# Graph attention layer with pre-layernorm, sparse neighbour lists and dense fallback

A Trainium2 kernel in raw Bass, and a series of changes to it. Each change is traced through the code, then its result is given.

Each engine runs its own stream, and explicit semaphore waits order them. Two loops over `G` groups of four tiles first put the neighbour rows and the `x` rows through small tanh networks, filling a DRAM `table`, while the vector engine searches the adjacency and the scalar engine sums it. A software pipeline then runs one `step` per tile: step t scores tile t+1, transposes the gathered columns of t+2, lists the entries of t+4, and mixes and writes the result of t. Most of its semaphores start at `R` or 1, so `through(t)` or `group_through(g)` means that the tile or group is done. Before the steps from `SEARCH` on, a comparison of counts with sums and a test of the slots against `E` set `flag`, and a dense path recomputes the right half when the lists were incomplete.

## The inputs

The reference program's inputs, by name, type and shape:

~~~text
x: float32 [4096, 256]
adj: int32 [4096, 4096]
L0_gnn_neigh: float32 [4096, 256]
L0_gnn_Wx1: float32 [256, 32]
L0_gnn_bx1: float32 [32]
L0_gnn_Wx2: float32 [32, 32]
L0_gnn_bx2: float32 [32]
L0_gnn_Wn1: float32 [256, 32]
L0_gnn_bn1: float32 [32]
L0_gnn_Wn2: float32 [32, 32]
L0_gnn_bn2: float32 [32]
L0_gnn_Wv: float32 [256, 128]
L0_gnn_bv: float32 [128]
L0_gnn_Wfx: float32 [256, 128]
L0_gnn_bfx: float32 [128]
~~~

## The kernel

This version passes the check below. Parts that the changes do not touch are left out, as marked.

~~~python
import concourse.bass as bass
from concourse import mybir
from contextlib import ExitStack
def preln_gnn(nc, x, adj, neigh, Wx1, bx1, Wx2, bx2, Wn1, bn1, Wn2, bn2, Wv, bv, Wfx, bfx, out):
    f32, bf16, f16, i32, u32 = (mybir.dt.float32, mybir.dt.bfloat16, mybir.dt.float16, mybir.dt.int32,
                                mybir.dt.uint32)
    ALU = mybir.AluOpType
    ACT = mybir.ActivationFunctionType
    AX = mybir.AxisListType
    P = 128
    N, D = x.shape
    M = neigh.shape[0]
    H = Wx1.shape[1]
    DO = Wv.shape[1]
    KD = D // P
    R = 4
    G = N // (P * R)
    NT = N // P
    GW = P * R
    TW = DO + H
    MC = M // P
    Q = M // 512
    BIG = float(2 ** 100)
    EPS = 1e-5
    NQ = 4
    QW = M // NQ
    QP = QW + 8
    S = NQ * 8
    SS = S + 1
    C = 5
    E = C * P
    NONE = 8192
# ... lines 33 to 39 left out
    with ctx:
        def sb(name, shape, dt=f32):
            return ctx.enter_context(nc.sbuf_tensor(name, shape, dt))
        def sem(name):
            return ctx.enter_context(nc.semaphore(name))
        table = nc.dram_tensor("table", (M + 1, TW), f32).ap()
# ... lines 46 to 114 left out
        counts = sb("counts", [P, NT])
        sums = sb("sums", [P, NT])
        slots = sb("slots", [P, NT])
        bad = sb("bad", [P, 2, NT])
# ... lines 119 to 121 left out
        L = adjt[2][:].rearrange("p q w -> p (q w)")[:, 0:M].bitcast(f32)
        masked = adjt[3][:].rearrange("p q w -> p (q w)")[:, 0:M // 2].bitcast(bf16)
        naT = shared[0:H, :]
        V = xright
# ... lines 126 to 128 left out
        PT = [rowsT[1][:, k, :] for k in range(2)]
# ... lines 130 to 136 left out
        bankA = ctx.enter_context(nc.psum_tensor("bankA", [P, 1024], f32))
        bankB = ctx.enter_context(nc.psum_tensor("bankB", [P, 1024], f32))
        bankC = ctx.enter_context(nc.psum_tensor("bankC", [P, 1024], f32))
        bankD = ctx.enter_context(nc.psum_tensor("bankD", [P, 512], f32))
        bankF = ctx.enter_context(nc.psum_tensor("bankF", [P, 512], f32))
# ... lines 142 to 156 left out
        NVC = 8 + R
        NWL = 12
# ... lines 159 to 193 left out
        scanned = sem("scanned")
        spare_valid = sem("spare_valid")
        spare_cum = sem("spare_cum")
        total_ready = sem("total_ready")
# ... lines 198 to 204 left out
        picked = sem("picked")
        entries_copied = sem("entries_copied")
        hits_summed = sem("hits_summed")
        index_ready = sem("index_ready")
        gathered = [sem(f"gathered{r}") for r in range(R)]
        xat_ready = [sem(f"xat_ready{r}") for r in range(R)]
        colsT_made = sem("colsT_made")
        colsT_copied = sem("colsT_copied")
        scored = sem("scored")
        neg_ready = sem("neg_ready")
        leaky_ready = sem("leaky_ready")
        nmax_ready = sem("nmax_ready")
        exp_ready = sem("exp_ready")
        probT_made = sem("probT_made")
        probT_copied = sem("probT_copied")
        summed_up = sem("summed_up")
        sinv_ready = sem("sinv_ready")
# ... lines 222 to 245 left out
        pe_gate, dve_gate, pool_gate = sem("pe_gate"), sem("dve_gate"), sem("pool_gate")
        def ahead(g, r):
            return g + r // R, r % R
        def through(t):
            return t + 1 + R
        def group_through(g):
            return g + 2
        def group_exists(g):
            return not isinstance(g, int) or 0 <= g < G
        SEARCH = 3 * G
        PER_STEP = -(-2 * R * NQ // (SEARCH // 2 - 1))
        def quarters(k):
            return range(min(PER_STEP * k, 2 * R * NQ), min(PER_STEP * (k + 1), 2 * R * NQ))
        def group(g):
            return slice(R * g, R * (g + 1)) if isinstance(g, int) else bass.ds(R * g, R)
        def column(t):
            return slice(t, t + 1) if isinstance(t, int) else bass.ds(t, 1)
        def step_of(step, first, last):
            for t in range(first, last + 1):
                step(t // R, t % R)
        def exists(g, r):
            return not isinstance(g, int) or 0 <= R * g + r < NT
        block = ctx.enter_context(nc.Block())
        @block.sync
        def _(sp):
            def load(dst, src):
                sp.dma_start(dst, src).then_inc(weights_loaded, 16)
            for s, a, b_, c, d_ in (("n", Wn1, Wn2, Wv, bn1), ("x", Wx1, Wx2, Wfx, bx1)):
                load(w1[s][:], a.rearrange("(k p) h -> p k h", p=P))
                load(w2[s][:], b_)
                load(ww[s][:], c.rearrange("(k p) h -> p k h", p=P))
                load(b1[s][:], d_.rearrange("(h a) -> h a", a=1))
            load(b2x[:], bx2.rearrange("(h a) -> h a", a=1))
            load(b2n[:], bn2.partition_broadcast(P))
            load(bvb[:], bv.partition_broadcast(P))
            load(bfb[:], bfx.partition_broadcast(P))
            for r in range(R):
                sp.dma_start(adjt[r][:, :, 0:QW], adj_q[0, :, r]).then_inc(adj_loaded[r], 16)
            def adj_loads(g):
                for r in range(R):
                    t = R * g + r
                    sp.wait_ge(quarter_found, NQ * (t + 1))
                    sp.wait_ge(adj_summed, 2 * (t + 1) + 1)
                    sp.dma_start(adjt[r][:, :, 0:QW], adj_q[g + 1, :, r]).then_inc(adj_loaded[r], 16)
            with sp.Fori(0, 2) as g:
                adj_loads(g)
            with sp.Fori(0, G) as g:
                sp.dma_start(xright[:, bass.ds(R * g, R), :], x_v[g, :, :, DO:D]).then_inc(xright_loaded, 16)
            with sp.Fori(2, G - 1) as g:
                adj_loads(g)
            with sp.Fori(0, G) as g:
                sp.wait_ge(result_ready, through(R * g + R - 1))
                sp.dma_start(out_v[g, :, :, DO:D], xright[:, bass.ds(R * g, R), :]).then_inc(result_stored, 16)
            sp.wait_ge(result_stored, 16 * G)
            sp.wait_ge(flag_ready, 1)
            incomplete = sp.value_load(flag[0:1, 0:1], min_val=0, max_val=1)
            with sp.If(incomplete != 0):
                for b in range(2):
                    sp.wait_ge(xs.stored[b], 16 * (G // 2 + 1))
                sp.dma_start(V[:], tab_r[:, :, 0:DO]).then_inc(d_table, 16)
                sp.dma_start(na, tab_r[:, :, DO:TW]).then_inc(d_table, 16)
                for r in range(2):
                    sp.dma_start(d_adjt[r], adj_v[0, :, r, :]).then_inc(d_adj[r], 16)
                def dense_loads(g, last):
                    sp.wait_ge(d_right, R * g + 1)
                    sp.dma_start(xres[:], x_v[g, :, :, DO:D]).then_inc(d_xres, 16)
                    for r in range(2, R):
                        sp.wait_ge(d_mask, R * g + r - 1)
                        sp.dma_start(d_adjt[r % 2], adj_v[g, :, r, :]).then_inc(d_adj[r % 2], 16)
                    for r in range(0 if last else 2):
                        sp.wait_ge(d_mask, R * g + r + 3)
                        sp.dma_start(d_adjt[r], adj_v[g + 1, :, r, :]).then_inc(d_adj[r], 16)
                with sp.Fori(0, G - 1) as g:
                    dense_loads(g, False)
                dense_loads(G - 1, True)
# ... lines 321 to 324 left out
            def fill(t, v):
                nc.gpsimd.memset(t, v).then_inc(filled, 1)
                nfilled[0] += 1
# ... lines 328 to 333 left out
            def select(m, op, fill_, base, mult=1, step=-1, n=P):
                pool.wait_ge(filled, nfilled[0])
                nc.gpsimd.affine_select(out=m, in_=m, compare_op=op, fill=fill_, base=base,
                                        pattern=[[step, n]], channel_multiplier=mult).then_inc(filled, 1)
                nfilled[0] += 1
# ... lines 339 to 363 left out
            def reload(j, b, src, loaded):
                pool.wait_ge(nb.transposed, 2 * (j + 1))
                pool.dma_start(rows[b][:], src).then_inc(loaded, 16)
            def add_values(j, b):
                pool.wait_ge(nb.wide_copied, j + 2)
                pool.wait_ge(vsum_added, j + 2)
                nc.gpsimd.tensor_tensor(vsum[:], vsum[:], tab[b][:, :, 0:DO], ALU.add).then_inc(vsum_added, 1)
            def rstds(j):
                pool.wait_ge(var_ready, R * (j + 1))
                pool.wait_ge(shift_ready, j + 1)
                pool.sem_inc(pool_gate, 1)
                nc.gpsimd.tensor_scalar(vareps[:], meanvar[:, :, 1], EPS, None, ALU.add).then_inc(vareps_ready, 1)
                pool.wait_ge(vareps_ready, j + 1)
                pool.wait_ge(h_ready, R * j + 1)
                nc.gpsimd.tensor_tensor(rstd[:], vareps[:], halfneg[:], ALU.pow).then_inc(rstd_ready, 1)
# ... lines 379 to 389 left out
            def biases(j, b, it):
                pool.wait_ge(xs.rows_loaded[b], 16 * (it + 1))
                pool.wait_ge(xs.wide_copied, j + 1)
                nc.gpsimd.tensor_tensor(xbias[:], rows[b][:, :, 0:DO],
                                        bfb[:].unsqueeze(1).to_broadcast([P, R, DO]),
                                        ALU.add).then_inc(xbias_ready, 1)
# ... lines 396 to 421 left out
        def _(pe):
            def transposes(sd, j, src):
                for k, copied in enumerate((sd.T0_copied, sd.T1_copied)):
                    pe.wait_ge(copied, j + 1)
                    for r in range(R):
                        last = nc.tensor.transpose(psT[k][:, r * P:(r + 1) * P], src[:, r, k * P:(k + 1) * P], ident[:])
                    last.then_inc(sd.transposed, 1)
# ... lines 429 to 436 left out
            def wide(sd, j, b):
                pe.wait_ge(sd.wide_copied, j + 1)
                for r in range(R):
                    for k in range(KD):
                        last = nc.tensor.matmul(psW[b][:, r * DO:(r + 1) * DO], rowsT[b][:, k, r * P:(r + 1) * P],
                                                ww[sd.name][:, k, :], start=k == 0, stop=k == KD - 1)
                last.then_inc(sd.wide, 1)
# ... lines 444 to 451 left out
            def second_x(j, b):
                pe.wait_ge(xs.tanh_ready, j + 2)
                pe.wait_ge(xs.second_copied, j + 1)
                pe.sem_inc(pe_gate, 1)
                nc.tensor.matmul(psS[b][0:H, :], w2["x"][:], tanhT[:], start=True, stop=True).then_inc(xs.second, 1)
# ... lines 457 to 460 left out
            def neigh_group(j, b, nxt, last):
                hidden(nb, j, b)
                if not last:
                    pe.wait_ge(nb.rows_loaded[1 - b], nxt)
                    transposes(nb, j + 1, rows[1 - b])
                wide(nb, j, b)
                second_n(j, b)
# ... lines 468 to 481 left out
            def x_group(j, b, last):
                hidden(xs, j, b)
                if not last:
                    pe.wait_ge(h_ready, R * (j + 2) + 1)
                    transposes(xs, j + 1, hgrp)
                wide(xs, j, b)
                second_x(j, b)
# ... lines 489 to 496 left out
            def ends(g):
                pe.wait_ge(total_ready, group_through(g))
                pe.wait_ge(hits_summed, C * through(R * g - 1))
                pe.sem_inc(pe_gate, 1)
                nc.tensor.matmul(psStart, before[:], total[:], start=True, stop=True)
                nc.tensor.matmul(psEnd, upto[:], total[:], start=True, stop=True).then_inc(ends_ready, 1)
            def diff(g):
                pe.wait_ge(places_ready, group_through(g))
                pe.wait_ge(result_ready, through(R * (g - 1) - 1))
                pe.sem_inc(pe_gate, 1)
                nc.tensor.matmul(psDiff, nextdiff[:], places[:, group(g), :], start=True, stop=True).then_inc(diff_made, 1)
            def pick(g, r):
                t = R * g + r
                pe.wait_ge(passed_ready, through(t))
                pe.wait_ge(diffs_copied, group_through(g))
                pe.wait_ge(hits_summed, C * through(t - 1))
                for c in range(C):
# ... lines 514 to 517 left out
            def turn_cols(g, r):
                t = R * g + r
                pe.wait_ge(gathered[r], 16 * C * (g + 1))
                pe.wait_ge(colsT_copied, through(t - 1))
                for c in range(C):
                    last = nc.tensor.transpose(bankA[0:H, c * P:(c + 1) * P], cols[r][:, c, DO:TW], ident[:])
                last.then_inc(colsT_made, 1)
            def scores(g, r):
                t = R * g + r
                pe.wait_ge(colsT_copied, through(t))
                pe.wait_ge(xat_ready[r], 16 * (g + 1))
                pe.wait_ge(leaky_ready, through(t - 1))
# ... lines 530 to 534 left out
            def turn_probs(g, r):
                t = R * g + r
                pe.wait_ge(exp_ready, through(t))
                pe.wait_ge(probT_copied, through(t - 1))
                for c in range(C):
                    last = nc.tensor.transpose(psProbT[:, c * P:(c + 1) * P], prob[r % 2][:, c * P:(c + 1) * P], ident[:])
                last.then_inc(probT_made, 1)
            def mix(g, r):
                t = R * g + r
                pe.wait_ge(probT_copied, through(t))
                pe.wait_ge(result_ready, through(t - 1))
                if r == 0:
                    pe.wait_ge(diffs_copied, group_through(g))
                for c in range(C):
                    last = nc.tensor.matmul(psOut, probT[:, c * P:(c + 1) * P], cols[r][:, c, 0:DO],
                                            start=c == 0, stop=c == C - 1)
                last.then_inc(summed_up, 1)
            def step(g, r):
                t1, t2, t4 = ahead(g, r + 1), ahead(g, r + 2), ahead(g, r + 4)
                if r == 0 and group_exists(g + 1):
                    diff(g + 1)
                if exists(*t1):
                    scores(*t1)
                if exists(*t4):
                    pick(*t4)
                if exists(g, r):
                    turn_probs(g, r)
                if exists(*t2):
                    turn_cols(*t2)
                if r == 3 and group_exists(g + 2):
                    ends(g + 2)
                if exists(g, r):
                    mix(g, r)
            for s in (picked, colsT_made, scored, probT_made, summed_up):
# ... lines 569 to 572 left out
            with pe.Fori(0, 2) as it:
                for k in range(SEARCH // 2):
                    step(*ahead(SEARCH // 2 // R * it, k))
            pe.wait_ge(result_ready, through(SEARCH - 1))
            pe.wait_ge(check_step, 3)
            nc.tensor.matmul(psCheck, onesf[:], slots[:], start=True, stop=True).then_inc(check_sum, 1)
            pe.wait_ge(check_step, 6)
            nc.tensor.matmul(psCheck[:, 0:1], onesf[:], badsum[:], start=True, stop=True).then_inc(check_sum, 1)
            pe.wait_ge(flag_ready, 1)
            step_of(step, SEARCH, NT - 1)
            pe.wait_ge(flag_ready, 1)
            incomplete = pe.value_load(flag[0:1, 0:1], min_val=0, max_val=1)
            with pe.If(incomplete != 0):
                pe.wait_ge(result_ready, through(NT - 1))
                pe.wait_ge(d_table, 32)
                for q in range(Q):
                    if q >= 2:
                        pe.wait_ge(d_naT_copied, q - 1)
                    for c in range(4):
                        last = nc.tensor.transpose(dbank[q % 2][0:H, c * P:(c + 1) * P], na[:, 4 * q + c, :], ident[:])
                    last.then_inc(d_naT, 1)
                pe.wait_ge(d_naT_copied, Q)
                with pe.Fori(0, G) as g:
                    pe.wait_ge(d_xag, g + 1)
                    for r in range(R):
                        t = R * g + r
                        pe.wait_ge(d_mask, t + 1)
                        for q in range(Q):
                            pe.wait_ge(d_leaky, Q * t + q + 1)
                            nc.tensor.matmul(dbank[q % 2], identb[:], masked[:, q * 512:(q + 1) * 512], start=True, stop=False)
                            nc.tensor.matmul(dbank[q % 2], xag[:, r * P:(r + 1) * P], naT[:, q * 512:(q + 1) * 512],
                                             start=False, stop=True).then_inc(d_score, 1)
                        def weights_T(u):
                            pe.wait_ge(d_pt[u % 2], (Q // 2) * t + u // 2 + 1)
                            for c in range(4):
                                last = nc.tensor.transpose(dbank[2 + u % 2][:, c * P:(c + 1) * P],
                                                           L[:, (4 * u + c) * P:(4 * u + c + 1) * P], ident[:])
                            last.then_inc(d_xpose, 1)
                        pe.wait_ge(d_exp, t + 1)
                        pe.wait_ge(d_right, t + 1)
                        weights_T(0)
                        for u in range(Q):
                            if u + 1 < Q:
                                weights_T(u + 1)
                            pe.wait_ge(d_pt[u % 2], (Q // 2) * t + u // 2 + 2)
                            for c in range(4):
                                last = nc.tensor.matmul(dbank[4][:, 0:DO], PT[u % 2][:, c * P:(c + 1) * P], V[:, 4 * u + c, :],
                                                        start=(u == 0 and c == 0), stop=(u == Q - 1 and c == 3))
                        last.then_inc(d_agg, 1)
        @block.scalar
        def _(act):
            for s in (nb.T0_copied, nb.tanh_ready, xs.T0_copied, xs.tanh_ready, xs.second_copied, h_ready):
                act.sem_inc(s, 1)
            for s in (entries_copied, colsT_copied, neg_ready, exp_ready, probT_copied):
                act.sem_inc(s, R)
            for b in range(2):
                act.sem_inc(nb.stored[b], 16)
                act.sem_inc(xs.stored[b], 16)
            act.wait_ge(weights_loaded, 16 * NWL)
            def add_up(g, r, half):
                if half == 0:
                    act.wait_ge(adj_loaded[r], 16 * (g + 1))
                act.wait_ge(adj_summed, 2 * (R * g + r) + half + 1)
                nc.scalar.activation(sink[:], adjt[r][:, 2 * half:2 * half + 2, 0:QW], ACT.Relu,
                                     accum_out=adjsum[:, R * g + r, half:half + 1]).then_inc(adj_summed, 1)
            def copy_T0(sd, j):
                act.wait_ge(sd.transposed, 2 * j + 1)
                nc.scalar.activation(rowsT[j % 2][:, 0, :], psT[0], ACT.Copy).then_inc(sd.T0_copied, 1)
            def tanh(sd, j):
                act.wait_ge(sd.hidden, j + 1)
                nc.scalar.activation(tanhT[:], psH[0:H, :], ACT.Tanh, bias=b1[sd.name][:]).then_inc(sd.tanh_ready, 1)
            def normalise(j):
                act.wait_ge(shift_ready, j + 2)
                if j > 0:
                    act.wait_ge(xs.transposed, 2 * j)
                for i in range(R):
                    nc.scalar.activation(hgrp[:, i, :], rows[j % 2][:, i, :], ACT.Relu, scale=rstd[:, i:i + 1],
                                         bias=shift[:, i:i + 1]).then_inc(h_ready, 1)
            copy_T0(nb, 0)
            for j in range(G):
                g, r = j // R, j % R
                tanh(nb, j)
                if j + 1 < G:
                    copy_T0(nb, j + 1)
                else:
                    normalise(0)
                    copy_T0(xs, 0)
                    normalise(1)
                add_up(g, r, 0)
                add_up(g, r, 1)
                act.wait_ge(nb.second_copied, j + 2)
                act.wait_ge(nb.wide_copied, j + 2)
                act.dma_start(tab_w[j], tab[j % 2][:]).then_inc(nb.stored[j % 2], 16)
            for j in range(G):
                g, r = (G + j) // R, j % R
                tanh(xs, j)
                if j == 0:
                    act.wait_ge(mean_ready, 1)
                    act.wait_ge(consts_ready, 6 + R)
                    nc.scalar.activation(vmean[:, 0:DO], psMean, ACT.Copy).then_inc(vmean_copied, 1)
                    act.wait_ge(vmean_copied, 1)
                    act.dma_start(table[M:M + 1, :], vmean[:]).then_inc(mean_stored, 16)
                if j + 1 < G:
                    copy_T0(xs, j + 1)
                add_up(g, r, 0)
                act.wait_ge(xs.second, j + 1)
                nc.scalar.activation(xaT[:, j * GW:(j + 1) * GW], psS[j % 2][0:H, :], ACT.Identity,
                                     bias=b2x[:]).then_inc(xs.second_copied, 1)
                if j + 2 < G:
                    normalise(j + 2)
                add_up(g, r, 1)
                act.wait_ge(xs.wide_copied, j + 2)
                act.dma_start(out_v[j, :, :, 0:DO], left[j % 2][:]).then_inc(xs.stored[j % 2], 16)
            for b in range(2):
                act.wait_ge(xs.stored[b], 16 * (G // 2 + 1))
            act.wait_ge(xs.second_copied, G + 1)
            def copy_colsT(g, r):
                t = R * g + r
                act.wait_ge(colsT_made, through(t))
                act.wait_ge(scored, through(t - 1))
                nc.scalar.activation(colsT[:], psColsT, ACT.Copy).then_inc(colsT_copied, 1)
            def negative_part(g, r):
                t = R * g + r
                act.wait_ge(scored, through(t))
                act.wait_ge(leaky_ready, through(t - 1))
                nc.scalar.activation(neg, psScore, ACT.Relu, scale=-0.99).then_inc(neg_ready, 1)
            def exponentials(g, r):
                t = R * g + r
                act.wait_ge(nmax_ready, through(t))
                act.wait_ge(sinv_ready, through(t - 2))
                nc.scalar.activation(prob[r % 2][:], prob[r % 2][:], ACT.Exp, bias=snmax[r % 2][:],
                                     accum_out=ssum[r % 2][:]).then_inc(exp_ready, 1)
            def copy_probT(g, r):
                t = R * g + r
                act.wait_ge(probT_made, through(t))
                act.wait_ge(summed_up, through(t - 1))
                nc.scalar.activation(probT[:], psProbT, ACT.Copy).then_inc(probT_copied, 1)
            def copy_entries(g, r):
                t = R * g + r
                act.wait_ge(picked, through(t))
                act.wait_ge(hits_summed, C * through(t - 1))
                nc.scalar.activation(entries[:], psPick[:, :, SS:2 * SS], ACT.Copy).then_inc(entries_copied, 1)
            def load_xat(g, r):
                t = R * g + r
                act.wait_ge(scored, through(t - R))
                act.dma_start(xat[r][:], xaT[:, bass.ds(t * P, P)]).then_inc(xat_ready[r], 16)
            def step(g, r, sums=()):
                t1, t2, t4, t5 = ahead(g, r + 1), ahead(g, r + 2), ahead(g, r + 4), ahead(g, r + 5)
                if exists(*t1):
                    negative_part(*t1)
                if exists(*t4):
                    copy_entries(*t4)
                if exists(*t5):
                    load_xat(*t5)
                for half in sums[0:1]:
                    add_up(*half)
                if exists(g, r):
                    copy_probT(g, r)
                if exists(*t1):
                    exponentials(*t1)
                if exists(*t2):
                    copy_colsT(*t2)
                for half in sums[1:]:
                    add_up(*half)
            step_of(step, -6, -1)
            with act.Fori(0, 2) as it:
                for k in range(SEARCH // 2):
                    sums = [(*ahead(G // 2 + 2 * it, n // NQ), n % NQ // 2) for n in quarters(k) if n % 2]
                    step(*ahead(SEARCH // 2 // R * it, k), sums)
            step_of(step, SEARCH, NT - 1)
            act.wait_ge(flag_ready, 1)
            incomplete = act.value_load(flag[0:1, 0:1], min_val=0, max_val=1)
            with act.If(incomplete != 0):
                act.sem_inc(d_pt[0], 1)
                act.sem_inc(d_stored, 16)
                with act.Fori(0, G) as g:
                    nc.scalar.activation(xag[:], xaT[:, bass.ds(g * GW, GW)], ACT.Copy).then_inc(d_xag, 1)
                    for r in range(R):
                        t = R * g + r
                        for q in range(Q):
                            act.wait_ge(d_score, Q * t + q + 1)
                            act.wait_ge(d_leaky, Q * t + q + 1)
                            nc.scalar.activation(negpart[q % 2], dbank[q % 2], ACT.Relu, scale=-0.99).then_inc(d_neg, 1)
                        act.wait_ge(d_nmax, t + 1)
                        act.wait_ge(d_rinv, t + 1)
                        nc.scalar.activation(L, L, ACT.Exp, bias=nmax[:], accum_out=rsum[:]).then_inc(d_exp, 1)
                        for u in range(0, Q, 2):
                            act.wait_ge(d_xpose, Q * t + u + 1)
                            nc.scalar.activation(PT[0], dbank[2], ACT.Copy).then_inc(d_pt[0], 1)
                    act.wait_ge(d_right, R * (g + 1) + 1)
                    act.wait_ge(result_stored, 16 * G)
                    act.dma_start(out_v[g, :, :, DO:D], right[:]).then_inc(d_stored, 16)
                act.wait_ge(d_stored, 16 * (G + 1))
        @block.vector
        def _(dve):
            for s in (nb.T1_copied, nb.wide_copied, nb.second_copied, xs.T1_copied, xs.wide_copied, shift_ready,
                      adj_summed):
                dve.sem_inc(s, 1)
            for s in (scanned, total_ready, spare_cum, spare_valid, end_copied, columns_ready, places_ready,
                      diffs_copied):
                dve.sem_inc(s, 1)
            dve.sem_inc(hits_summed, R * C)
            for s in (passed_ready, index_ready, leaky_ready, nmax_ready, sinv_ready, result_ready):
                dve.sem_inc(s, R)
            dve.sem_inc(vsum_added, 2)
            for t, v in [(ones_i[:], 1), (restart[:, :, 0:1], 0.0), (restart[:, :, 1:SS], 1.0), (valid[:, :, S:SS], 0.0), (onesb[:], 1.0), (onesf[:], 1.0), (meanw[:], 1.0 / M),
                         (places[:, :, SS + S:2 * SS], 0.0)] + [(adjt[r][:, :, QW:QP], 1) for r in range(R)]:
                nc.vector.memset(t, v).then_inc(vec_consts, 1)
            dve.wait_ge(vec_consts, NVC)
            dve.wait_ge(weights_loaded, 16 * NWL)
            dve.wait_ge(consts_ready, 6 + R)
            def find(g, r, q):
# ... lines 785 to 791 left out
            def keep(g):
                dve.wait_ge(quarter_found, NQ * R * (g + 1))
                nc.vector.tensor_scalar(valid[:, group(g), 0:S], found[:], float(QW), None, ALU.is_lt).then_inc(valid_ready, 1)
                nc.vector.tensor_scalar(places[:, group(g), SS:SS + S], found[:], -1.0, None, ALU.mult).then_inc(value_ready, 1)
            def copy_T1(sd, j):
                dve.wait_ge(sd.transposed, 2 * j + 2)
                nc.vector.tensor_copy(rowsT[j % 2][:, 1, :], psT[1]).then_inc(sd.T1_copied, 1)
            def moments(j):
                dve.wait_ge(xs.rows_loaded[j % 2], 16 * (j // 2 + 1))
                for i in range(R):
                    nc.vector.bn_stats(stats[:, i, :], rows[j % 2][:, i, :]).then_inc(stats_ready, 1)
                dve.wait_ge(stats_ready, R * (j + 1))
                for i in range(R):
                    nc.vector.bn_aggr(meanvar[:, i, :], stats[:, i, :]).then_inc(var_ready, 1)
            def shifts(j):
                dve.wait_ge(rstd_ready, j + 1)
                dve.wait_ge(var_ready, R * (j + 1))
                if j > 0:
                    dve.wait_ge(h_ready, R * j + 1)
                nc.vector.scalar_tensor_tensor(shift[:], meanvar[:, :, 0], -1.0, rstd[:], ALU.mult,
                                               ALU.mult).then_inc(shift_ready, 1)
# ... lines 813 to 825 left out
                dve.wait_ge(nb.stored[b], 16 * (j // 2 + 1))
                dve.wait_ge(vsum_added, j + 1)
                nc.vector.tensor_tensor(tab[b][:, :, 0:DO], psW[b].rearrange("p (r d) -> p r d", r=R),
                                        bvb[:].unsqueeze(1).to_broadcast([P, R, DO]), ALU.add).then_inc(nb.wide_copied, 1)
                dve.wait_ge(nb.second, j + 1)
                nc.vector.tensor_tensor(tab[b][:, :, DO:TW], psS[b][:, 0:R * H].rearrange("p (r d) -> p r d", r=R),
                                        b2n[:].unsqueeze(1).to_broadcast([P, R, H]), ALU.add).then_inc(nb.second_copied, 1)
                find(g, r, 2)
                if j == G - 2:
                    moments(0)
                if j == G - 1:
                    copy_T1(xs, 0)
                    shifts(1)
                find(g, r, 3)
                if r == R - 1:
                    keep(g)
            for j in range(G):
                g, r, b = (G + j) // R, j % R, j % 2
                find(g, r, 0)
                if j + 1 < G:
                    copy_T1(xs, j + 1)
                if j + 2 < G:
                    moments(j + 2)
                find(g, r, 1)
                dve.wait_ge(xs.wide, j + 1)
                dve.wait_ge(xbias_ready, j + 1)
                dve.wait_ge(xs.stored[b], 16 * (j // 2 + 1))
                nc.vector.tensor_tensor(left[b][:], psW[b].rearrange("p (r d) -> p r d", r=R), xbias[:],
                                        ALU.add).then_inc(xs.wide_copied, 1)
                if j + 2 < G:
                    shifts(j + 2)
                find(g, r, 2)
                find(g, r, 3)
                if r == R - 1:
                    keep(g)
            def count(g):
                dve.wait_ge(valid_ready, group_through(g))
                dve.wait_ge(end_copied, group_through(g - 1))
                dve.wait_ge(columns_ready, group_through(g - 1))
                flat = slice(R * SS * g, R * SS * (g + 1)) if isinstance(g, int) else bass.ds(R * SS * g, R * SS)
                nc.vector.tensor_tensor_scan(cum[:].rearrange("p r s -> p (r s)"), restart[:].rearrange("p r s -> p (r s)"),
                                             valid[:].rearrange("p t s -> p (t s)")[:, flat], 0.0, ALU.mult, ALU.add).then_inc(scanned, 1)
                dve.wait_ge(scanned, group_through(g))
                nc.vector.tensor_scalar(total[:], cum[:, :, S - 1], 1.0, None, ALU.max).then_inc(total_ready, 1)
                nc.vector.tensor_scalar(cum[:, :, S], cum[:, :, S - 1], 1.0, None, ALU.max).then_inc(spare_cum, 1)
                nc.vector.tensor_scalar(valid[:, group(g), S], cum[:, :, S - 1], 0.0, None, ALU.is_equal).then_inc(spare_valid, 1)
            def place(g):
                dve.wait_ge(ends_ready, group_through(g))
                dve.wait_ge(spare_cum, group_through(g))
                dve.wait_ge(spare_valid, group_through(g))
                nc.vector.tensor_tensor(cum[:], cum[:], psStart.unsqueeze(2).to_broadcast([P, R, SS]),
                                        ALU.add).then_inc(columns_ready, 1)
                nc.vector.tensor_copy(end[:, group(g)], psEnd).then_inc(end_copied, 1)
                dve.wait_ge(value_ready, group_through(g))
                dve.wait_ge(columns_ready, group_through(g))
                nc.vector.tensor_tensor(places[:, group(g), 0:SS], cum[:], valid[:, group(g), :], ALU.mult).then_inc(places_ready, 1)
            def copy_diffs(g):
                dve.wait_ge(diff_made, group_through(g))
                nc.vector.tensor_copy(diffs[:, group(g), :], psDiff.rearrange("p (r s) -> p r s", r=R)).then_inc(diffs_copied, 1)
            def pass_by(g, r):
                t = R * g + r
                dve.wait_ge(end_copied, group_through(g))
                dve.wait_ge(scored, through(t - R))
                nc.vector.tensor_scalar(passed[r][:], colno[:], end[:, column(t)], None, ALU.is_ge).then_inc(passed_ready, 1)
            def list_up(g, r):
                t = R * g + r
                dve.wait_ge(entries_copied, through(t))
                for c in range(C):
                    nc.vector.scalar_tensor_tensor(hit[:, c, :], psPick[:, c, 0:SS], colid[:, c:c + 1], entries[:, c, :],
                                                   ALU.is_equal, ALU.mult,
                                                   accum_out=hitsum[:, c:c + 1]).then_inc(hits_summed, 1)
                dve.wait_ge(hits_summed, C * through(t))
                dve.wait_ge(colsT_made, through(t - R))
                nc.vector.tensor_scalar(index[r][:], hitsum[:], -1.0, float(NONE), ALU.mult, ALU.add).then_inc(index_ready, 1)
            def leaky(g, r):
                t = R * g + r
                b = r % 2
                dve.wait_ge(neg_ready, through(t))
                dve.wait_ge(probT_made, through(t - 2))
                dve.sem_inc(dve_gate, 1)
                nc.vector.tensor_tensor_reduce(out=prob[b][:], in0=psScore, in1=neg, scale=1.0, scalar=-3.0e38,
                                               op0=ALU.add, op1=ALU.max, accum_out=smax[b][:]).then_inc(leaky_ready, 1)
                dve.wait_ge(leaky_ready, through(t))
                nc.vector.tensor_scalar(snmax[b][:], smax[b][:], -1.0, None, ALU.mult).then_inc(nmax_ready, 1)
            def invert(g, r):
                t = R * g + r
                dve.wait_ge(exp_ready, through(t))
                dve.wait_ge(result_ready, through(t - 2))
                nc.vector.reciprocal(sinv[r % 2][:], ssum[r % 2][:]).then_inc(sinv_ready, 1)
            def result(g, r):
                t = R * g + r
                dve.wait_ge(sinv_ready, through(t))
                dve.wait_ge(summed_up, through(t))
                nc.vector.scalar_tensor_tensor(xright[:, t, :], psOut, sinv[r % 2][:], xright[:, t, :], ALU.mult,
                                               ALU.add).then_inc(result_ready, 1)
            def step(g, r, finds=()):
                t1, t4, t5 = ahead(g, r + 1), ahead(g, r + 4), ahead(g, r + 5)
                def search(part):
                    for z, place_, q in finds[part:part + 1]:
                        find(z, place_, q)
                        if place_ == R - 1 and q == NQ - 1:
                            keep(z)
                if r == 0 and group_exists(g + 1):
                    copy_diffs(g + 1)
                search(0)
                if exists(*t4):
                    list_up(*t4)
                if exists(*t1):
                    leaky(*t1)
                search(1)
                if r == 3 and group_exists(g + 2):
                    place(g + 2)
                if exists(*t5):
                    pass_by(*t5)
                if exists(g, r):
                    invert(g, r)
                    result(g, r)
                search(2)
                if r == 2 and group_exists(g + 2):
                    count(g + 2)
            dve.wait_ge(xright_loaded, 16 * G)
            step_of(step, -6, -1)
            with dve.Fori(0, 2) as it:
                for k in range(SEARCH // 2):
                    finds = [(*ahead(G // 2 + 2 * it, n // NQ), n % NQ) for n in quarters(k)]
                    step(*ahead(SEARCH // 2 // R * it, k), finds)
            dve.wait_ge(valid_ready, G + 1)
            nc.vector.tensor_reduce(counts[:], valid[:, :, 0:S], AX.X, ALU.add).then_inc(check_step, 1)
            dve.wait_ge(adj_summed, 2 * NT + 1)
            nc.vector.tensor_tensor(sums[:], adjsum[:, :, 0], adjsum[:, :, 1], ALU.add).then_inc(check_step, 1)
            dve.wait_ge(check_step, 2)
            nc.vector.tensor_scalar(slots[:], counts[:], 1.0, None, ALU.max).then_inc(check_step, 1)
            nc.vector.tensor_tensor(bad[:, 0, :], sums[:], counts[:], ALU.not_equal).then_inc(check_step, 1)
            dve.wait_ge(check_sum, 1)
            nc.vector.tensor_scalar(bad[:, 1, :], psCheck, float(E), None, ALU.is_gt).then_inc(check_step, 1)
            dve.wait_ge(check_step, 5)
            nc.vector.tensor_reduce(badsum[:], bad[:], AX.XY, ALU.add).then_inc(check_step, 1)
            dve.wait_ge(check_sum, 2)
            nc.vector.tensor_scalar(flag[:], psCheck[0:1, 0:1], 0.0, None, ALU.is_gt).then_inc(flag_ready, 1)
            step_of(step, SEARCH, NT - 1)
            dve.wait_ge(flag_ready, 1)
            incomplete = dve.value_load(flag[0:1, 0:1], min_val=0, max_val=1)
            with dve.If(incomplete != 0):
                dve.sem_inc(d_leaky, 2)
                dve.sem_inc(d_pt[1], 1)
                dve.sem_inc(d_right, 1)
                dve.sem_inc(d_rinv, 1)
                for q in range(Q):
                    dve.wait_ge(d_naT, q + 1)
                    nc.vector.tensor_copy(naT[:, q * 512:(q + 1) * 512], dbank[q % 2][0:H, :]).then_inc(d_naT_copied, 1)
                with dve.Fori(0, G) as g:
                    for r in range(R):
                        t = R * g + r
                        dve.wait_ge(d_adj[r % 2], 32 * g + 16 * (r // 2) + 16)
                        nc.vector.tensor_scalar(masked, d_adjt[r % 2], 0.0, -BIG, ALU.is_le, ALU.mult).then_inc(d_mask, 1)
                        for q in range(Q):
                            dve.wait_ge(d_neg, Q * t + q + 1)
                            dve.sem_inc(dve_gate, 1)
# ... lines 984 to 1003 left out
_INS = ["x", "adj"] + ["L0_gnn_" + n for n in
        ("neigh", "Wx1", "bx1", "Wx2", "bx2", "Wn1", "bn1", "Wn2", "bn2", "Wv", "bv", "Wfx", "bfx")]
def kernel(**inputs):
# ... lines 1007 to 1011 left out
    for name in _INS:
        a = np.ascontiguousarray(inputs[name])
        arrays[name] = a
        args.append(nc.dram_tensor(name, a.shape, mybir.dt.from_np(a.dtype), kind="ExternalInput").ap())
    args.append(nc.dram_tensor("out", arrays["x"].shape, mybir.dt.float32, kind="ExternalOutput").ap())
# ... lines 1017 to 1019 left out
~~~

## The check

Each version is built for the chip and then run in the instruction-level simulator with its race detector on. The run must end, and the outputs must be finite and agree with the reference within bounds. A version can fail by a data race (a PSUM bank conflict among them), a semaphore race, a deadlock, NaN or inf, wrong values, a read of memory that it has not written, or a refusal by the build. The simulator fills memory that was never written with NaN and refuses most reads of bytes that still belong to an earlier tile.

## Change 1, to the kernel above

~~~diff
--- before.py
+++ after.py
@@ -623,7 +623,7 @@
         def _(act):
             for s in (nb.T0_copied, nb.tanh_ready, xs.T0_copied, xs.tanh_ready, xs.second_copied, h_ready):
                 act.sem_inc(s, 1)
-            for s in (entries_copied, colsT_copied, neg_ready, exp_ready, probT_copied):
+            for s in (colsT_copied, neg_ready, exp_ready, probT_copied):
                 act.sem_inc(s, R)
             for b in range(2):
                 act.sem_inc(nb.stored[b], 16)
@@ -724,15 +724,13 @@
                     copy_entries(*t4)
                 if exists(*t5):
                     load_xat(*t5)
-                for half in sums[0:1]:
-                    add_up(*half)
                 if exists(g, r):
                     copy_probT(g, r)
+                if exists(*t2):
+                    copy_colsT(*t2)
                 if exists(*t1):
                     exponentials(*t1)
-                if exists(*t2):
-                    copy_colsT(*t2)
-                for half in sums[1:]:
+                for half in sums:
                     add_up(*half)
             step_of(step, -6, -1)
             with act.Fori(0, 2) as it:
@@ -928,10 +926,10 @@
                 if r == 0 and group_exists(g + 1):
                     copy_diffs(g + 1)
                 search(0)
+                if exists(*t1):
+                    leaky(*t1)
                 if exists(*t4):
                     list_up(*t4)
-                if exists(*t1):
-                    leaky(*t1)
                 search(1)
                 if r == 3 and group_exists(g + 2):
                     place(g + 2)
~~~

The change drops `entries_copied` from the semaphores that the scalar engine raises by `R` at its start, runs `copy_colsT` before `exponentials`, puts all `add_up` calls last, and runs `leaky` before `list_up`. Two things are to be checked: whether `entries_copied` still reaches the `through(t)` for which `list_up` waits, and whether the new orders leave no cycle of waits among the engines.

`through(t)` returns `t + 1 + R`, so with `R = 4` the wait `dve.wait_ge(entries_copied, through(t))` in `list_up` asks for 5 at tile 0. In the kernel above the start loop supplies 4 and `copy_entries(0)` the fifth. With the name out of the tuple, `copy_entries(0)` brings the count to 1, and reaching 5 takes the copies of tiles 0 to 4.

Steps run from -6, so the vector engine meets `list_up(0)` in step -4, ahead of that step's `pass_by(1)`. It stops there with `passed_ready` at 4 + 1 = 5. The tensor engine's `pick(1)` in step -3 waits for 6. The scalar engine's `copy_entries(1)` waits for `picked` at 6, then for `hits_summed` at `C * through(0)` = 25, whose last 5 come from `list_up(0)`. The four missing copies stand at or behind that wait, so the circle is closed.

The new orders play no part: in steps -4 and -3 `leaky`, `copy_colsT` and `exponentials` name negative tiles, which `exists` rejects, and `sums` is empty.

Verdict: it deadlocks.

Result: the version deadlocked.

~~~text
DeadlockException: Deadlock detected!
simulate(): machine quiescent with 10 timeline(s) still parked — deadlock:
  Core 0: ACT waits for PE, PE waits for DVE, DVE waits for ACT.
  The program has branches, so an instruction said to be still to come may never run.
  Core 0: ACT is stuck at I-3114 (EventSemaphore, just before kernel.py:714): picked (Sem161) is 5 and must be >= 6. PE I-1011 (Matmult, kernel.py:516) would add 1, but comes 15 instructions after I-996, where PE is stuck; 18 more instructions would add to it.
  Core 0: PE is stuck at I-996 (EventSemaphore, just before kernel.py:514): passed_ready (Sem160) is 5 and must be >= 6. DVE I-4490 (TensorScalarPtr, kernel.py:887) would add 1, but comes 8 instructions after I-4480, where DVE is stuck; 18 more instructions would add to it.
[cut]
~~~

## Change 2, to the kernel above

~~~diff
--- before.py
+++ after.py
@@ -724,15 +724,13 @@
                     copy_entries(*t4)
                 if exists(*t5):
                     load_xat(*t5)
-                for half in sums[0:1]:
-                    add_up(*half)
                 if exists(g, r):
                     copy_probT(g, r)
+                if exists(*t2):
+                    copy_colsT(*t2)
                 if exists(*t1):
                     exponentials(*t1)
-                if exists(*t2):
-                    copy_colsT(*t2)
-                for half in sums[1:]:
+                for half in sums:
                     add_up(*half)
             step_of(step, -6, -1)
             with act.Fori(0, 2) as it:
@@ -872,11 +870,11 @@
             def place(g):
                 dve.wait_ge(ends_ready, group_through(g))
                 dve.wait_ge(spare_cum, group_through(g))
-                dve.wait_ge(spare_valid, group_through(g))
                 nc.vector.tensor_tensor(cum[:], cum[:], psStart.unsqueeze(2).to_broadcast([P, R, SS]),
                                         ALU.add).then_inc(columns_ready, 1)
                 nc.vector.tensor_copy(end[:, group(g)], psEnd).then_inc(end_copied, 1)
                 dve.wait_ge(value_ready, group_through(g))
+                dve.wait_ge(spare_valid, group_through(g))
                 dve.wait_ge(columns_ready, group_through(g))
                 nc.vector.tensor_tensor(places[:, group(g), 0:SS], cum[:], valid[:, group(g), :], ALU.mult).then_inc(places_ready, 1)
             def copy_diffs(g):
@@ -928,10 +926,10 @@
                 if r == 0 and group_exists(g + 1):
                     copy_diffs(g + 1)
                 search(0)
+                if exists(*t1):
+                    leaky(*t1)
                 if exists(*t4):
                     list_up(*t4)
-                if exists(*t1):
-                    leaky(*t1)
                 search(1)
                 if r == 3 and group_exists(g + 2):
                     place(g + 2)
~~~

The change moves the wait on `spare_valid` in `place` below the add into `cum`, and reorders calls in the scalar and vector `step` functions. Two things are to be checked: whether the instruction that raises `spare_valid` has finished reading `cum` before the add overwrites it, and whether `copy_colsT` ahead of `exponentials` and `leaky` ahead of `list_up` leave every wait reachable.

In `count`, the instructions that raise `total_ready`, `spare_cum` and `spare_valid` read `cum[:, :, S - 1]` in that order. The add in `place` has `cum[:]` as output and overwrites that column. Ahead of it now stand `ends_ready`, which goes back through `ends` to `total_ready`, and `spare_cum`, whose 2 for group 0 comes from the instruction just before the last reader. `count(0)` closes step -6, and `place(0)` is the next vector work, in step -5. So nothing orders the `spare_valid` instruction's read before the add's write.

Queue order does not replace the wait: the Trainium skill's page "VectorE: DVE Perf Modes" calls the gap between vector ops a start-to-start gap, and lets an op that is not held start earlier. The moved wait comes after the add and guards only column `S` of `valid` for the multiply.

The reordered calls are reachable. `copy_colsT` for tile t+2 follows `turn_probs` of tile t, whose `exp_ready` dates from step t-1. `leaky` needs `negative_part`, which opens the scalar step.

Verdict: it fails with a data race.

Result: the version failed with a data race.

~~~text
RaceCondition: Single-core race (core 0)
WRITE(cum) without proper synchronization with prior op READ(cum) which is DVE instruction #200, but this WRITE is only synchronized with DVE instructions through #199.
Prior Instruction I-4466 : DVE TensorScalarPtr out=[dt.float32@valid_set+32:[[1056, 128], [33, 4]]] in=[dt.float32@cum_set+31:[[132, 128], [33, 4]], 0] op0=AluOpType.is_equal reverse0=False op1=AluOpType.bypass reverse1=False apply_transpose=False is_tensor_scalar_addr=False is_scalar_tensor_tensor=False is_tensor_tensor_scan=False negate_second_output=False  update:S[spare_valid]++1
[cut]
~~~

## Change 3, to the kernel above

~~~diff
--- before.py
+++ after.py
@@ -724,15 +724,13 @@
                     copy_entries(*t4)
                 if exists(*t5):
                     load_xat(*t5)
-                for half in sums[0:1]:
-                    add_up(*half)
                 if exists(g, r):
                     copy_probT(g, r)
+                if exists(*t2):
+                    copy_colsT(*t2)
                 if exists(*t1):
                     exponentials(*t1)
-                if exists(*t2):
-                    copy_colsT(*t2)
-                for half in sums[1:]:
+                for half in sums:
                     add_up(*half)
             step_of(step, -6, -1)
             with act.Fori(0, 2) as it:
@@ -928,10 +926,10 @@
                 if r == 0 and group_exists(g + 1):
                     copy_diffs(g + 1)
                 search(0)
+                if exists(*t1):
+                    leaky(*t1)
                 if exists(*t4):
                     list_up(*t4)
-                if exists(*t1):
-                    leaky(*t1)
                 search(1)
                 if r == 3 and group_exists(g + 2):
                     place(g + 2)
~~~

The change runs `copy_colsT` before `exponentials` and all `add_up` calls last in the scalar engine's `step`, and runs `leaky` before `list_up` in the vector engine's. Two things are to be checked: whether `scores` has finished reading `colsT` before `copy_colsT` overwrites it for the next tile, and whether the new orders leave no cycle of waits among the scalar, vector and tensor engines.

In step t, `copy_colsT` handles tile t+2 and keeps `act.wait_ge(scored, through(t - 1))`, which for that tile is the count for the scores of tile t+1. `negative_part` of tile t+1 has already waited for that count at the head of the scalar step. `exponentials` touches `prob`, `snmax` and `ssum`, not `colsT`. The overwrite therefore follows the last scores that read the old columns, whichever of the two calls comes first.

`copy_colsT` of t+2 needs `turn_cols` of t+2, behind `turn_probs` of t, which needs `exp_ready` of tile t from step t-1, not the exponentials now behind the copy. `leaky` of t+1 needs `negative_part` of t+1, ahead of the copy, and `turn_probs` of t-1. `list_up` of t+4 needs `copy_entries` of t+4, also ahead of the copy; its `pick` needs `pass_by` of t+4 and `list_up` of t+3, both from step t-1. An `add_up` waits for a load released by the tile `R` earlier, 16 quarters back. The scores of t+1, which `negative_part` needs, wait for `copy_colsT` of t+1 and `leaky` of t, both from step t-1. Each of these waits leads to earlier work.

Verdict: it passes the check.

Result: the version passed the check.
